# A change to a kernel

A Trainium2 kernel in raw Bass for eight cores. Each change is traced through the code before it is run; then its result is given, and at the end why.

## The inputs

The reference program's inputs, by name, type and shape, before any split over the cores:

~~~text
x: float32 [2, 2048, 512]
ctx_768: float32 [2, 77, 384]
L0_xattn_norm_g: float32 [512]
L0_xattn_norm_b: float32 [512]
L0_xattn_tnorm_g: float32 [384]
L0_xattn_tnorm_b: float32 [384]
L0_xattn_Wq: float32 [512, 512]
L0_xattn_bq: float32 [512]
L0_xattn_Wk: float32 [384, 512]
L0_xattn_bk: float32 [512]
L0_xattn_Wv: float32 [384, 512]
L0_xattn_bv: float32 [512]
L0_ffn_U1: float32 [512, 128]
L0_ffn_V1: float32 [128, 2048]
L0_ffn_b1: float32 [2048]
L0_ffn_U2: float32 [2048, 128]
L0_ffn_V2: float32 [128, 512]
L0_ffn_b2: float32 [512]
~~~

## The kernel

This version passes the check below. Parts that the changes do not touch are left out, as marked.

~~~python
from contextlib import ExitStack
import numpy as np
import concourse.bass as bass
from concourse import mybir
ALU = mybir.AluOpType
ACT = mybir.ActivationFunctionType
AX = mybir.AxisListType
F32 = mybir.dt.float32
F32R = mybir.dt.float32r
P = 128
CORES = 8
EPS = 1e-5
HEADS = 16
DMA = 16
VECS = (("ng", 4), ("nb", 4), ("tg", 3), ("tb", 3), ("bq", 4), ("bk", 4), ("b1", 16))
def xattn_ffn(nc, x, ctx, vecs, rows, Wq, Wk, Wv, U1, V1, U2, V2, out):
    TB, D = x.shape
    N, L = ctx.shape
    F = V1.shape[1]
    RANK = V2.shape[0]
    HD = D // HEADS
    DC, LC, FC, TT = D // P, L // P, F // P, TB // P
    J = P // HD
    G = HEADS // J
    TH = TB // 2
    FP = FC // 2
    SCALE = float(HD) ** -0.5
    RING = 3
    HOLD = 3
    assert TB == 512 and D == 512 and RANK == P and J == 4 and DC == G
    with ExitStack() as stack:
        def sb(name, shape, dt=F32):
            return stack.enter_context(nc.sbuf_tensor(name, shape, dt))
        def sem(name):
            return stack.enter_context(nc.semaphore(name))
# ... lines 36 to 50 left out
        qh = sb("qh", [P, G, TB], F32R)
        ql = sb("ql", [P, G, TB], F32R)
        kf = sb("kf", [P, G, N])
        kbd = sb("kbd", [P, G, J * N], F32R)
# ... lines 55 to 70 left out
        ident = sb("ident", [P, P])
# ... lines 72 to 93 left out
        for name, n in VECS:
            col[name] = vec[:, at:at + n]
            at += n
        quad = stack.enter_context(nc.psum_tensor("quad", [P, J, 512], F32))
        high = [stack.enter_context(nc.psum_tensor(f"bank{i}", [P, 512], F32))[:] for i in range(J, 8)]
        bank = [quad[:, i, :] for i in range(J)] + high
        ctx_bank, key_bank, val_bank, mean_bank = bank[5], bank[4], bank[6], bank[5]
        turn_bank = [bank[0:2], bank[4:6]]
        q_bank = [[bank[6], bank[7], bank[6], bank[7]], [bank[7], bank[6], bank[7], bank[6]]]
        max_bank = [bank[0:4], [bank[4], bank[5], bank[4], bank[5]]]
        turned_max = [bank[0], bank[7]]
        y_bank = [[bank[4], bank[5]], [bank[5], bank[0]]]
        sum_bank = [bank[6], bank[6]]
        yb_bank = [[bank[7], bank[4]], [bank[3], bank[0]]]
        back_bank = [[bank[1], bank[2]], [bank[5], bank[3]]]
        p_bank = [bank[7], bank[0]]
# ... lines 110 to 144 left out
        def half_cols(half):
            return slice(TH * half, TH * (half + 1))
        def tile_cols(t):
            return slice(P * t, P * (t + 1))
        block = stack.enter_context(nc.Block())
# ... lines 150 to 171 left out
            sp.wait_ge(out_done, DMA * TT)
        @block.tensor
        def _(pe):
            def warm_up(n):
                pe.wait_ge(ident_done, 1)
                for _ in range(n):
                    pe.matmul(bank[7][:, 0:P], ident[:], ident[:], start=True, stop=True)
            def turn_context():
                pe.wait_ge(ctx_norm, 1)
                for c in range(LC):
                    mm = pe.transpose(ctx_bank[:, N * c:N * (c + 1)], c_nrm[:, P * c:P * (c + 1)], ident[0:N, 0:N])
                mm.then_inc(ct_full, 1)
            def turn(t):
                half, i = divmod(t, 2)
                pe.wait_ge(norm_done, t + 1)
                if t == 2:
                    pe.wait_ge(ct_done, LC)
                    pe.wait_ge(kf_done, 1)
                for c in range(DC):
                    o = turn_bank[half][c // 2]
                    at = TH * (c % 2) + P * i
                    mm = pe.transpose(o[:, at:at + P], xn[:, t, P * c:P * (c + 1)], ident[:])
                    if c % 2 == 1:
                        mm.then_inc(xt_full, 1)
            def keys(c):
                pe.wait_ge(wk_in[c], DMA)
                pe.wait_ge(ct_done, c + 1)
                for g in range(G):
                    mm = pe.matmul(key_bank[:, N * g:N * (g + 1)], wk[:, c, P * g:P * (g + 1)], c_t[:, c, :],
                                   start=(c == 0 and g == 0), stop=(c == LC - 1 and g == G - 1))
                if c == LC - 1:
                    mm.then_inc(k_full, 1)
            def values(c):
                if c == 0:
                    pe.wait_ge(wv_in, DMA)
                    pe.wait_ge(q_lo, G - 1)
                mm = pe.matmul(val_bank[0:N, :], c_t[:, c, :], wv[:, c, :], start=(c == 0), stop=(c == LC - 1))
                if c == LC - 1:
                    mm.then_inc(v_full, 1)
            def mean_u1():
                pe.wait_ge(u1_sum, 1)
                pe.wait_ge(xth_done, DC)
                pe.wait_ge(xt_dve, 4)
                pe.matmul(mean_bank[:, 0:RANK], inv_d[:].to_broadcast([P, P]), u1_chunks[:], start=True,
                          stop=True).then_inc(mean_full, 1)
            def project_q(half, g):
                o = q_bank[half][g]
                n = G * half + g
# ... lines 220 to 223 left out
                if n >= 2:
                    pe.wait_ge(q_lo, G if n == G else n - 1)
                if half == 0:
                    for i, c in enumerate((0, 2, 1, 3)):
                        if g == 0:
                            pe.wait_ge(xt_dve if c >= 2 else xt_act, i // 2 + 1)
                        mm = pe.matmul(o[:, 0:TH], wq[:, g, P * c:P * (c + 1)], xt[:, c, 0:TH],
                                       start=(i == 0), stop=(i == DC - 1))
# ... lines 232 to 246 left out
            def max_pass(half, g, k):
                t, s = 2 * half + k, 2 * g + k
                pe.wait_ge(q_hi, G * half + g + 1)
                if half == 0 and s == 0:
                    pe.wait_ge(kbd_dve, 2)
                    pe.wait_ge(kbd_act, 2)
                if half == 1 and s == 0:
                    pe.wait_ge(u1_done, 1)
                deep = 4 if half == 0 else 2
                if s >= deep:
                    pe.wait_ge(max_done, 2 * G * half + s + 1 - deep)
                pe.matmul(max_bank[half][s % 4][:, 0:J * N], qh[:, g, tile_cols(t)], kbd[:, g, :],
                          start=True, stop=True).then_inc(max_full, 1)
            def turn_max(half):
                pe.wait_ge(max_done, 2 * G * (half + 1))
                if half == 1:
                    pe.wait_ge(q_lo, 2 * G)
                for k in range(2):
                    mm = pe.transpose(turned_max[half][:, P * k:P * (k + 1)], mneg[:, 2 * half + k, :], ident[:])
                mm.then_inc(mt_full, 1)
            def scores(half, pair):
                if half or pair:
                    pe.wait_ge(exp_done, G * half + 2 * pair)
                if pair == 0:
                    pe.wait_ge(mt_done, half + 1)
                    pe.wait_ge(q_lo, G * half + G)
                if half == 0 and pair == 0:
                    pe.wait_ge(select_done, 1)
# ... lines 275 to 291 left out
                mm.then_inc(sc_full, 1)
            def weights_values(half, g):
                pe.wait_ge(exp_done, G * half + (g + 1 if half == 0 or g < 2 else G))
                if half == 0 and g == 0:
                    pe.wait_ge(v_done, 1)
                    pe.wait_ge(ones_done, G)
                    pe.wait_ge(max_done, 4 * G)
                    pe.wait_ge(q_lo, 2 * G)
                if half == 1 and g == 0:
                    pe.wait_ge(rinv_done, 2)
                at = slice(TH * (g % 2), TH * (g % 2 + 1))
                for j in range(J):
                    hd = J * g + j
                    mm = pe.matmul(y_bank[half][g // 2][HD * j:HD * (j + 1), at], vs[:, HD * hd:HD * (hd + 1)],
                                   w[:, half, hd, :], start=True, stop=True)
                if g % 2:
                    mm.then_inc(y_full, 1)
                for j in range(J):
                    hd = J * g + j
                    mm = pe.matmul(sum_bank[half][HD * j:HD * (j + 1), 0:TH], ones[:, g, :], w[:, half, hd, :],
                                   start=(g == 0), stop=(g == G - 1))
                if g == G - 1:
                    mm.then_inc(sum_full, 1)
            def turn_y(half):
# ... lines 316 to 322 left out
                for k in range(2):
# ... lines 324 to 326 left out
                    mm.then_inc(yb_full, 1)
            def turn_back(t):
                half, k = divmod(t, 2)
                if half == 0:
                    pe.wait_ge(exp_done, 2 * G)
                pe.wait_ge(x1_done, t + 1)
                for c in range(DC):
                    mm = pe.transpose(back_bank[half][k][:, P * c:P * (c + 1)], x1[:, t, P * c:P * (c + 1)], ident[:])
                mm.then_inc(back_full, 1)
# ... lines 336 to 355 left out
            def hidden(half, pair):
                n = FP * half + pair
                if pair == 0:
                    pe.wait_ge(mid_hi, half + 1)
                if n == 0:
                    pe.wait_ge(v1_lo, 4)
                if n >= RING:
                    pe.wait_ge(gelu_done, 2 * (n + 1 - RING))
                for i in range(2):
                    cols = slice(P * (2 * pair + i), P * (2 * pair + i + 1))
                    o = h_bank[n % RING][:, TH * i:TH * (i + 1)]
                    pe.matmul(o, v1s[:, 0, cols], mid[:, 0, half_cols(half)], start=True, stop=False)
                    pe.matmul(o, v1s[:, 1, cols], mid[:, 0, half_cols(half)], start=False, stop=False)
                    if pair == 0:
                        pe.wait_ge(mid_done, half + 1)
                    mm = pe.matmul(o, v1s[:, 0, cols], mid[:, 1, half_cols(half)], start=False, stop=True)
                mm.then_inc(h_full, 1)
            def down2_hi(half, pair):
                n = FP * half + pair
                if half == 0:
                    pe.wait_ge(h_hi_act, pair + 1)
                else:
                    pe.wait_ge(h_hi_dve, pair + 1)
                if n == 0:
                    pe.wait_ge(u2_lo, 4)
                o = u2_bank[half][:, 0:TH]
                for i in range(2):
                    f = 2 * pair + i
                    for part in range(2):
                        pe.matmul(o, u2s[:, part, f, :], hs[0][:, n % HOLD, TH * i:TH * (i + 1)],
                                  start=(f == 0 and part == 0), stop=False)
            def down2_lo(half, pair):
                n = FP * half + pair
                o = u2_bank[half][:, 0:TH]
                pe.wait_ge(h_lo, n + 1)
                for i in range(2):
                    f = 2 * pair + i
                    mm = pe.matmul(o, u2s[:, 0, f, :], hs[1][:, n % HOLD, TH * i:TH * (i + 1)],
                                   start=False, stop=(f == FC - 1))
                mm.then_inc(h_used, 1)
            def up2(t):
# ... lines 397 to 400 left out
                pe.matmul(out_bank[t][:], mid2[:, 0, tile_cols(t)], v2s[:, 0, :], start=True, stop=False)
                pe.matmul(out_bank[t][:], mid2[:, 0, tile_cols(t)], v2s[:, 1, :], start=False, stop=False)
                pe.wait_ge(mid2_done, t + 1)
                pe.matmul(out_bank[t][:], mid2[:, 1, tile_cols(t)], v2s[:, 0, :], start=False, stop=True).then_inc(out_full, 1)
            warm_up(10)
            warm_up(1)
            turn_context()
            warm_up(1)
            warm_up(1)
            warm_up(1)
            warm_up(1)
            warm_up(1)
            keys(0)
            warm_up(1)
            keys(1)
            turn(0)
            turn(1)
            keys(2)
            project_q(0, 0)
            warm_up(1)
            project_q(0, 1)
            max_pass(0, 0, 0)
            project_q(0, 2)
            max_pass(0, 0, 1)
            turn(2)
            max_pass(0, 1, 0)
            max_pass(0, 1, 1)
            max_pass(0, 2, 0)
            turn(3)
            values(0)
            project_q(0, 3)
            max_pass(0, 2, 1)
            values(1)
            values(2)
            max_pass(0, 3, 0)
            mean_u1()
            max_pass(0, 3, 1)
            project_q(1, 0)
            project_q(1, 1)
            max_pass(1, 0, 0)
            turn_max(0)
            max_pass(1, 0, 1)
            project_q(1, 2)
            max_pass(1, 1, 0)
            scores(0, 0)
            max_pass(1, 1, 1)
            max_pass(1, 2, 0)
            project_q(1, 3)
            max_pass(1, 2, 1)
            max_pass(1, 3, 0)
            max_pass(1, 3, 1)
            scores(0, 1)
            turn_max(1)
            weights_values(0, 0)
            weights_values(0, 1)
            scores(1, 0)
            weights_values(0, 2)
            weights_values(0, 3)
            scores(1, 1)
            turn_y(0)
# ... lines 461 to 466 left out
            down1(0)
            spread_rstd(0)
            turn_y(1)
            hidden(0, 0)
            hidden(0, 1)
            hidden(0, 2)
            turn_back(2)
            hidden(0, 3)
            turn_back(3)
            hidden(0, 4)
            down2_hi(0, 0)
            down2_lo(0, 0)
            down2_hi(0, 1)
            hidden(0, 5)
            down2_lo(0, 1)
            down2_hi(0, 2)
            down2_lo(0, 2)
            down2_hi(0, 3)
            hidden(0, 6)
            down2_lo(0, 3)
            hidden(0, 7)
            down1(1)
            spread_rstd(1)
            down2_hi(0, 4)
            down2_lo(0, 4)
            down2_hi(0, 5)
            down2_lo(0, 5)
            down2_hi(0, 6)
            hidden(1, 0)
            hidden(1, 1)
            down2_lo(0, 6)
            hidden(1, 2)
            down2_hi(0, 7)
            hidden(1, 3)
            hidden(1, 4)
            down2_hi(1, 0)
            down2_lo(0, 7)
            down2_lo(1, 0)
            hidden(1, 5)
            down2_hi(1, 1)
            down2_lo(1, 1)
            hidden(1, 6)
            down2_hi(1, 2)
            down2_lo(1, 2)
            down2_hi(1, 3)
            down2_lo(1, 3)
            hidden(1, 7)
            up2(0)
            down2_hi(1, 4)
            down2_lo(1, 4)
            down2_hi(1, 5)
            down2_lo(1, 5)
            down2_hi(1, 6)
# ... lines 520 to 526 left out
        def _(act):
            def exp_table():
                act.wait_ge(consts, 1)
                act.activation(table[:], mhalf[:, 0:1], ACT.Exp)
            def gelu_table():
                act.activation(table[:], mhalf[:, 0:1], ACT.Gelu_apprx_tanh)
            def context():
                act.wait_ge(vec_in, DMA)
                act.wait_ge(ct_full, 1)
                for c in range(LC):
                    act.activation(c_t[:, c, :], ctx_bank[:, N * c:N * (c + 1)], ACT.Identity, bias=col["tb"][:, c:c + 1],
                                   scale=col["tg"][:, c:c + 1]).then_inc(ct_done, 1)
            def key_block(j):
                act.wait_ge(kh_done, 1)
                act.wait_ge(zeroed, 1)
                act.activation(kbd[HD * j:HD * (j + 1), :, N * j:N * (j + 1)], kh[HD * j:HD * (j + 1), :, :],
                               ACT.Copy).then_inc(kbd_act, 1)
            def turned():
                act.wait_ge(xt_full, 3)
                for c in range(2):
                    act.activation(xt[:, c, half_cols(0)], turn_bank[0][0][:, TH * c:TH * (c + 1)], ACT.Identity,
                                   bias=col["nb"][:, c:c + 1], scale=col["ng"][:, c:c + 1]).then_inc(xt_act, 1)
            def turned_hi(c):
                if c < 2:
                    act.wait_ge(xt_full, 7)
                else:
                    act.wait_ge(xt_dve, 4)
                act.activation(xth[:, c, :], turn_bank[1][c // 2][:, TH * (c % 2):TH * (c % 2 + 1)], ACT.Identity,
                               bias=col["nb"][:, c:c + 1], scale=col["ng"][:, c:c + 1]).then_inc(xth_done, 1)
            def query_weight_hi(g):
                act.wait_ge(wq_in[g], DMA)
                act.activation(wqs[:, 0, g, :], wq[:, g, :], ACT.Copy).then_inc(wq_hi, 1)
            def query(half, g):
                act.wait_ge(q_full, G * half + g + 1)
                act.activation(qh[:, g, half_cols(half)], q_bank[half][g][:, 0:TH], ACT.Identity,
                               bias=col["bq"][:, g:g + 1]).then_inc(q_hi, 1)
            def exponent(half, g):
                act.wait_ge(sc_full, 2 * half + g // 2 + 1)
                act.activation(w[:, half, J * g:J * (g + 1), :], quad[0:N, :, TH * (g % 2):TH * (g % 2 + 1)],
                               ACT.Exp).then_inc(exp_done, 1)
            def lift(half, i):
                act.wait_ge(y_full, 2 * half + i + 1)
                act.activation(yt[:, half, 2 * i:2 * i + 2, :], y_bank[half][i][:].rearrange("p (g t) -> p g t", g=2),
                               ACT.Copy).then_inc(yt_done, 1)
            def turned_back(t):
                half, k = divmod(t, 2)
                act.wait_ge(back_full, t + 1)
                if t == 0:
                    act.wait_ge(q_full, 2 * G)
                if t == 2:
                    act.wait_ge(p_full, 1)
                act.activation(xth[:, :, P * k:P * (k + 1)], back_bank[half][k][:].rearrange("p (c t) -> p c t", c=DC),
                               ACT.Copy).then_inc(x1t_done, 1)
            def down_weight_hi():
                act.wait_ge(u1_done, 1)
                act.activation(u1s[:, 0], u1[:], ACT.Copy).then_inc(u1_hi, 1)
            def copy_p(half):
                act.wait_ge(p_full, half + 1)
                act.activation(p_sb[:, half_cols(half)], p_bank[half][:, 0:TH], ACT.Copy).then_inc(p_copy, 1)
            def weight_hi(part):
                cols = slice(D * part, D * (part + 1))
                act.wait_ge(v1_in, DMA)
                act.activation(v1s[:, 0, cols], v1[:, cols], ACT.Copy).then_inc(v1_hi, 1)
            def weight3_hi():
                act.wait_ge(v2_in, DMA)
                act.activation(v2s[:, 0, :], v2[:], ACT.Copy).then_inc(v2_hi, 1)
            def weight2_hi(part):
                four = slice(4 * part, 4 * (part + 1))
                act.wait_ge(u2_in, DMA)
                act.wait_ge(q_full, G + part + 1)
                act.activation(u2s[:, 0, four, :], u2[:, four, :], ACT.Copy).then_inc(u2_hi, 1)
            def gelu(half, pair):
                n = FP * half + pair
                act.wait_ge(h_full, n + 1)
                if n >= 2:
                    act.wait_ge(h_lo, n - 1)
                for i in range(2):
                    f = 2 * pair + i
                    act.activation(h[:, n % 2, TH * i:TH * (i + 1)], h_bank[n % RING][:, TH * i:TH * (i + 1)],
                                   ACT.Gelu_apprx_tanh, bias=col["b1"][:, f:f + 1]).then_inc(gelu_done, 1)
            def round_h(pair):
                act.wait_ge(gelu_done, 2 * pair + 2)
                if pair >= HOLD:
                    act.wait_ge(h_used, pair + 1 - HOLD)
                act.activation(hs[0][:, pair % HOLD, :], h[:, pair % 2, :], ACT.Copy).then_inc(h_hi_act, 1)
            exp_table()
            context()
            query_weight_hi(0)
            turned()
            key_block(2)
            query(0, 0)
            key_block(3)
            query_weight_hi(1)
            query_weight_hi(2)
            query_weight_hi(3)
            query(0, 1)
            query(0, 2)
            turned_hi(0)
            turned_hi(1)
            turned_hi(2)
            turned_hi(3)
            query(0, 3)
            query(1, 0)
            query(1, 1)
            weight2_hi(0)
            weight2_hi(1)
            query(1, 2)
            weight_hi(0)
            exponent(0, 0)
            exponent(0, 1)
            query(1, 3)
            weight2_hi(2)
            weight_hi(1)
            exponent(0, 2)
            exponent(0, 3)
            lift(0, 0)
            weight3_hi()
            weight_hi(2)
            exponent(1, 0)
            exponent(1, 1)
            weight2_hi(3)
            lift(0, 1)
            exponent(1, 2)
            exponent(1, 3)
            lift(1, 0)
            weight_hi(3)
            down_weight_hi()
            turned_back(0)
            turned_back(1)
            lift(1, 1)
            copy_p(0)
            gelu_table()
            gelu(0, 0)
            round_h(0)
            gelu(0, 1)
            turned_back(2)
            round_h(1)
            gelu(0, 2)
            round_h(2)
            gelu(0, 3)
            round_h(3)
            gelu(0, 4)
            round_h(4)
            turned_back(3)
            gelu(0, 5)
            gelu(0, 6)
            round_h(5)
            copy_p(1)
            round_h(6)
            gelu(0, 7)
            round_h(7)
            gelu(1, 0)
            gelu(1, 1)
            gelu(1, 2)
            gelu(1, 3)
            gelu(1, 4)
            gelu(1, 5)
            gelu(1, 6)
            gelu(1, 7)
        @block.vector
        def _(dve):
            def select_sums():
                dve.wait_ge(ident_done, 1)
                dve.tensor_reduce(select_raw[:], ident[:].rearrange("p (j i) -> p i j", j=J)[:, 0:G, :], AX.X,
                                  ALU.add).then_inc(select_sum, 1)
            def context_stats():
                dve.wait_ge(ctx_in, DMA)
                dve.bn_stats(cst[:], c_raw[:]).then_inc(ctx_step, 1)
            def context_variance():
                dve.wait_ge(ctx_step, 1)
                dve.bn_aggr(cmv[:], cst[:]).then_inc(ctx_step, 1)
# ... lines 698 to 712 left out
            def keys_hi():
                dve.wait_ge(kf_done, 1)
                dve.tensor_copy(kh[:], kf[:]).then_inc(kh_done, 1)
            def key_block(j):
                dve.wait_ge(kh_done, 1)
                dve.wait_ge(zeroed, 1)
                dve.tensor_copy(kbd[HD * j:HD * (j + 1), :, N * j:N * (j + 1)],
                                kh[HD * j:HD * (j + 1), :, :]).then_inc(kbd_dve, 1)
# ... lines 721 to 723 left out
            def u1_centred():
                dve.wait_ge(mean_full, 1)
                dve.tensor_tensor(u1[:], u1[:], mean_bank[:, 0:RANK].unsqueeze(1).to_broadcast([P, DC, RANK]),
                                  ALU.subtract).then_inc(u1_done, 1)
            def values_out():
                dve.wait_ge(v_full, 1)
                dve.wait_ge(rowv_in, DMA)
                dve.tensor_tensor(vs[:], val_bank[0:N, :], row_v[:], ALU.add).then_inc(v_done, 1)
            def stats1(t):
                dve.wait_ge(x_in[t], DMA)
                dve.bn_stats(st1[:, t, :], xs[:, t, :]).then_inc(st1_done, 1)
            def aggregate1(t):
                dve.wait_ge(st1_done, t + 1)
                dve.bn_aggr(mv1[:, t, :], st1[:, t, :]).then_inc(mv1_done, 1)
            def variance1(t):
                dve.wait_ge(mv1_done, t + 1)
                dve.tensor_scalar(var1[:, t:t + 1], mv1[:, t, 1:2], 1.0 + EPS, EPS * EPS, ALU.mult, ALU.add).then_inc(ln1_var, 1)
            def normalise(t):
                dve.wait_ge(ln1_rstd, t + 1)
                dve.tensor_scalar(xn[:, t, :], xs[:, t, :], mv1[:, t, 0:1], rs1[:, t:t + 1], ALU.subtract,
                                  ALU.mult).then_inc(norm_done, 1)
            def turned(half):
                dve.wait_ge(xt_full, 4 * half + 4)
                for c in range(2, DC):
                    dve.tensor_scalar(xt[:, c, half_cols(half)], turn_bank[half][1][:, TH * (c - 2):TH * (c - 1)],
                                      col["ng"][:, c:c + 1], col["nb"][:, c:c + 1], ALU.mult, ALU.add).then_inc(xt_dve, 1)
            def turned_low(c):
                dve.wait_ge(xth_done, 2)
                dve.tensor_scalar(xt[:, c, TH:TB], turn_bank[1][0][:, TH * c:TH * (c + 1)],
                                  col["ng"][:, c:c + 1], col["nb"][:, c:c + 1], ALU.mult, ALU.add).then_inc(xt_dve, 1)
            def tokens_lo():
                dve.wait_ge(xth_done, DC)
                dve.wait_ge(xt_dve, 6)
                dve.tensor_tensor(xtl[:], xt[:, :, TH:TB], xth[:], ALU.subtract).then_inc(xtl_done, 1)
            def query_lo(half, g):
                n = G * half + g
                dve.wait_ge(q_hi, n + 1)
                dve.scalar_tensor_tensor(out=ql[:, g, half_cols(half)], in0=q_bank[half][g][:, 0:TH],
                                         scalar=col["bq"][:, g:g + 1], in1=qh[:, g, half_cols(half)], op0=ALU.add,
                                         op1=ALU.subtract).then_inc(q_lo, 1)
            def reduce_max(half, g, k):
                t, s = 2 * half + k, 2 * g + k
                if s == 0 and half == 0:
                    dve.wait_ge(zeroed, 2)
                dve.wait_ge(max_full, 2 * G * half + s + 1)
                dve.tensor_reduce(mneg[:, t, g:g + HD * (J - 1) + 1:HD],
                                  max_bank[half][s % 4][:, 0:J * N].rearrange("p (j n) -> p j n", j=J), AX.X, ALU.max,
                                  negate=True).then_inc(max_done, 1)
            def turned_max_copy(half):
                dve.wait_ge(mt_full, half + 1)
                dve.tensor_copy(mneg_t[:, half_cols(half)], turned_max[half][:, 0:TH]).then_inc(mt_done, 1)
            def sums_copy(half):
                dve.wait_ge(sum_full, half + 1)
                dve.tensor_copy(sums[:, half, :], sum_bank[half][:, 0:TH]).then_inc(sums_done, 1)
            def invert(half):
                dve.wait_ge(sb_full, half + 1)
                for k in range(2):
                    dve.reciprocal(rinv[:, 2 * half + k, :].rearrange("p (g j) -> p g j", j=J),
                                   sum_bank[half][:, P * k:P * (k + 1)].rearrange("p (j i) -> p i j", j=J)[:, 0:G, :]).then_inc(rinv_done, 1)
            def divide(t):
                half, k = divmod(t, 2)
                dve.wait_ge(rinv_done, t + 1)
                dve.wait_ge(yb_full, t + 1)
                dve.tensor_tensor(y[:, t, :].rearrange("p (h d) -> p h d", d=HD),
                                  yb_bank[half][k][:].rearrange("p (h d) -> p h d", d=HD),
                                  rinv[:, t, :].unsqueeze(2).to_broadcast([P, HEADS, HD]), ALU.mult).then_inc(div_done, 1)
            def residual(t):
                dve.wait_ge(div_done, t + 1)
                dve.tensor_tensor(x1[:, t, :], xs[:, t, :], y[:, t, :], ALU.add).then_inc(x1_done, 1)
            def stats2(t):
                dve.wait_ge(x1_done, t + 1)
                dve.bn_stats(st2[:, t, :], x1[:, t, :]).then_inc(st2_done, 1)
            def aggregate2(t):
                dve.wait_ge(st2_done, t + 1)
                dve.bn_aggr(mv2[:, t, :], st2[:, t, :]).then_inc(mv2_done, 1)
            def back_lo(t):
                half, k = divmod(t, 2)
                dve.wait_ge(x1t_done, t + 1)
                dve.tensor_tensor(xtl[:, :, P * k:P * (k + 1)], back_bank[half][k][:].rearrange("p (c t) -> p c t", c=DC),
                                  xth[:, :, P * k:P * (k + 1)], ALU.subtract).then_inc(x1l_done, 1)
            def variance2(half):
                two = slice(2 * half, 2 * half + 2)
                dve.wait_ge(mv2_done, 2 * half + 2)
                dve.tensor_scalar(var2[:, two], mv2[:, two, 1], EPS, None, ALU.add).then_inc(ln2_var, 1)
            def middle(half):
                cols = half_cols(half)
                dve.wait_ge(p_copy, half + 1)
                dve.wait_ge(rsb_full, half + 1)
                dve.tensor_tensor(mid_f[:, cols], rsb_bank[half][:, 0:TH], p_sb[:, cols], ALU.mult).then_inc(mid_f_done, 1)
            def middle_hi(half):
                cols = half_cols(half)
                dve.wait_ge(mid_f_done, half + 1)
                dve.tensor_copy(mid[:, 0, cols], mid_f[:, cols]).then_inc(mid_hi, 1)
            def middle_lo(half):
                cols = half_cols(half)
                dve.wait_ge(mid_hi, half + 1)
                dve.tensor_tensor(mid[:, 1, cols], mid_f[:, cols], mid[:, 0, cols], ALU.subtract).then_inc(mid_done, 1)
            def split_hi(pair):
                n = FP + pair
                dve.wait_ge(gelu_done, 2 * n + 2)
                dve.wait_ge(h_used, n + 1 - HOLD)
                dve.tensor_copy(hs[0][:, n % HOLD, :], h[:, n % 2, :]).then_inc(h_hi_dve, 1)
            def split(half, pair):
                n = FP * half + pair
                dve.wait_ge(h_hi_dve if half else h_hi_act, pair + 1)
                dve.tensor_tensor(hs[1][:, n % HOLD, :], h[:, n % 2, :], hs[0][:, n % HOLD, :],
                                  ALU.subtract).then_inc(h_lo, 1)
            def middle2(t):
                half = t // 2
                dve.wait_ge(h_used, FP * (half + 1))
                at = P * (t % 2)
                dve.tensor_copy(mid2[:, 0, tile_cols(t)], u2_bank[half][:, at:at + P]).then_inc(mid2_hi, 1)
            def middle2_lo(t):
                at = P * (t % 2)
                dve.wait_ge(mid2_hi, t + 1)
                dve.tensor_tensor(mid2[:, 1, tile_cols(t)], u2_bank[t // 2][:, at:at + P], mid2[:, 0, tile_cols(t)],
                                  ALU.subtract).then_inc(mid2_done, 1)
            def result(t):
                dve.wait_ge(x1b_done, t + 1)
                dve.wait_ge(out_full, t + 1)
                dve.tensor_tensor(xo[:, t, :], out_bank[t][:], x1b[:, t, :], ALU.add).then_inc(out_sum, 1)
            context_stats()
            context_variance()
            context_eps()
            stats1(0)
            context_normalise()
            aggregate1(0)
            stats1(1)
            variance1(0)
            key_bias()
            normalise(0)
            aggregate1(1)
            variance1(1)
            normalise(1)
            turned(0)
            keys_out()
            keys_hi()
            key_block(0)
            stats1(2)
            key_block(1)
            aggregate1(2)
            query_lo(0, 0)
            variance1(2)
            stats1(3)
            aggregate1(3)
            normalise(2)
            variance1(3)
            select_sums()
            query_lo(0, 1)
            reduce_max(0, 0, 0)
            normalise(3)
            query_lo(0, 2)
            reduce_max(0, 0, 1)
            reduce_max(0, 1, 0)
            turned(1)
            u1_sums()
            turned_low(0)
            turned_low(1)
            reduce_max(0, 1, 1)
            reduce_max(0, 2, 0)
            query_lo(0, 3)
            tokens_lo()
            values_out()
            reduce_max(0, 2, 1)
            u1_centred()
            reduce_max(0, 3, 0)
            reduce_max(0, 3, 1)
            query_lo(1, 0)
            reduce_max(1, 0, 0)
            turned_max_copy(0)
            reduce_max(1, 0, 1)
            query_lo(1, 1)
            reduce_max(1, 1, 0)
            query_lo(1, 2)
            reduce_max(1, 1, 1)
            reduce_max(1, 2, 0)
            reduce_max(1, 2, 1)
            query_lo(1, 3)
            reduce_max(1, 3, 0)
            reduce_max(1, 3, 1)
            turned_max_copy(1)
            sums_copy(0)
            invert(0)
            divide(0)
            divide(1)
            residual(0)
            residual(1)
            stats2(0)
            stats2(1)
            aggregate2(0)
            sums_copy(1)
            aggregate2(1)
            variance2(0)
            back_lo(0)
            back_lo(1)
            middle(0)
            middle_hi(0)
            invert(1)
            middle_lo(0)
            divide(2)
            residual(2)
            divide(3)
            residual(3)
            split(0, 0)
            stats2(2)
            aggregate2(2)
            split(0, 1)
            stats2(3)
            aggregate2(3)
            variance2(1)
            split(0, 2)
            split(0, 3)
            split(0, 4)
            split(0, 5)
            back_lo(2)
            back_lo(3)
            middle(1)
            middle_hi(1)
            middle_lo(1)
            split(0, 6)
            split(0, 7)
            split_hi(0)
            split(1, 0)
            split_hi(1)
            split(1, 1)
            middle2(0)
            split_hi(2)
            middle2(1)
            split(1, 2)
            split_hi(3)
            split(1, 3)
            split_hi(4)
            split(1, 4)
            middle2_lo(0)
            split_hi(5)
            split(1, 5)
            split_hi(6)
            split(1, 6)
            split_hi(7)
            middle2_lo(1)
            split(1, 7)
            result(0)
            middle2(2)
            middle2(3)
            middle2_lo(2)
            middle2_lo(3)
# ... lines 970 to 973 left out
        def _(pool):
            def constants():
                pool.memset(mhalf[:], -0.5).then_inc(consts, 1)
                pool.memset(ident[:], 0.0).then_inc(consts, 1)
                pool.memset(inv_d[:], 1.0 / D)
            def identity():
                pool.wait_ge(consts, 2)
                pool.affine_select(out=ident[:], in_=ident[:], compare_op=ALU.not_equal, fill=1.0, base=0,
                                   pattern=[[-1, P]], channel_multiplier=1).then_inc(ident_done, 1)
            def clear_keys():
                pool.memset(kbd[:].bitcast(F32), 0.0).then_inc(zeroed, 1)
            def clear_maxima():
                pool.memset(mneg[:], 0.0).then_inc(zeroed, 1)
# ... lines 987 to 989 left out
            def rstd1(t):
                pool.wait_ge(ln1_var, t + 1)
                pool.tensor_tensor(rs1[:, t:t + 1], var1[:, t:t + 1], mhalf[:, 0:1], ALU.pow).then_inc(ln1_rstd, 1)
            def rstd2(half):
                two = slice(2 * half, 2 * half + 2)
                pool.wait_ge(ln2_var, half + 1)
                pool.tensor_tensor(rs2[:, two], var2[:, two], mhalf[:], ALU.pow).then_inc(ln2_rstd, 1)
            def ones_columns():
                pool.memset(ones[:], 0.0).then_inc(zeroed, 1)
                pool.wait_ge(zeroed, 3)
                for g in range(G):
                    pool.memset(ones[:, g, g:g + 1], 1.0).then_inc(ones_done, 1)
            def selector():
                pool.wait_ge(select_sum, 1)
                pool.tensor_copy(select[:], select_raw[:].unsqueeze(2).to_broadcast([P, G, N])).then_inc(select_done, 1)
            def keys_lo():
                pool.wait_ge(kh_done, 1)
                pool.tensor_tensor(kl[:], kf[:], kh[:], ALU.subtract).then_inc(kl_done, 1)
            def down_weight_lo():
                pool.wait_ge(u1_hi, 1)
                pool.tensor_tensor(u1s[:, 1], u1[:], u1s[:, 0], ALU.subtract).then_inc(u1_lo, 1)
            def query_weight_lo(g):
                pool.wait_ge(wq_hi, g + 1)
                pool.tensor_tensor(wqs[:, 1, g, :], wq[:, g, :], wqs[:, 0, g, :], ALU.subtract).then_inc(wq_lo, 1)
            def weight_lo(part):
                cols = slice(D * part, D * (part + 1))
                pool.wait_ge(v1_hi, part + 1)
                pool.tensor_tensor(v1s[:, 1, cols], v1[:, cols], v1s[:, 0, cols], ALU.subtract).then_inc(v1_lo, 1)
            def weight3_lo():
                pool.wait_ge(v2_hi, 1)
                pool.tensor_tensor(v2s[:, 1, :], v2[:], v2s[:, 0, :], ALU.subtract).then_inc(v2_lo, 1)
            def weight2_lo(part):
                four = slice(4 * part, 4 * (part + 1))
                pool.wait_ge(u2_hi, part + 1)
                pool.tensor_tensor(u2s[:, 1, four, :], u2[:, four, :], u2s[:, 0, four, :], ALU.subtract).then_inc(u2_lo, 1)
            def bias2(t):
                if t == 0:
                    pool.wait_ge(rowo_in, DMA)
                pool.wait_ge(x1_done, t + 1)
                pool.tensor_tensor(x1b[:, t, :], x1[:, t, :], row_o[:], ALU.add).then_inc(x1b_done, 1)
            constants()
            identity()
            context_rstd()
            rstd1(0)
            clear_keys()
            rstd1(1)
            query_weight_lo(0)
            rstd1(2)
            clear_maxima()
            rstd1(3)
            ones_columns()
            query_weight_lo(1)
            keys_lo()
            query_weight_lo(2)
            selector()
            weight2_lo(0)
            query_weight_lo(3)
            weight_lo(0)
            weight2_lo(1)
            down_weight_lo()
            weight3_lo()
            weight2_lo(2)
            weight_lo(1)
            weight_lo(2)
            bias2(0)
            weight2_lo(3)
            weight_lo(3)
            rstd2(0)
            bias2(1)
            rstd2(1)
            bias2(2)
            bias2(3)
def build():
    nc = bass.Bass("TRN2", target_bir_lowering=False, num_devices=CORES)
    shapes = [("x", (512, 512)), ("ctx", (77, 384)), ("vecs", (P, sum(n for _, n in VECS))), ("rows", (1, 1024)),
              ("Wq", (4, P, 512)), ("Wk", (P, 3, 512)), ("Wv", (P, 3, 512)), ("U1", (P, 4, 128)), ("V1", (P, 2048)),
              ("U2", (P, 16, 128)), ("V2", (P, 512))]
    args = [nc.dram_tensor(f"in_{n}", s, F32, kind="ExternalInput").ap() for n, s in shapes]
    args.append(nc.dram_tensor("out", (512, 512), F32, kind="ExternalOutput").ap())
    xattn_ffn(nc, *args)
    return nc
def kernel(**inputs):
# ... lines 1072 to 1075 left out
    B, T, D = x.shape
    per_batch = CORES // B
    TB = T // per_batch
# ... lines 1079 to 1097 left out
~~~

## The check

Each version is built for the chip and then run in the instruction-level simulator with its race detector on. The run must end, and the outputs must be finite and agree with the reference within bounds. A version can fail by a data race, a semaphore race, a deadlock, NaN or inf, wrong values, a read of memory that it has not written, or a refusal by the build. The simulator fills memory that was never written with NaN and refuses most reads of bytes that still belong to an earlier tile. The race detector takes semaphore waits and drains, with what follows from them, as order. Queue order serves between TensorE's matmuls and transposes, except in the row-tile case below; on another engine it does not order a compute instruction's write after an earlier compute instruction's read, whatever the distance. It also counts as data races, when nothing orders them, two engines on one PSUM bank and 32-partition quadrant, reads included; two matmuls from different row tiles of one tiling mode into one bank and quadrant; and two Pool instructions in which different Q7 cores both read or both write the same 16 partitions, the cores being counted from each operand's start partition. A wait on an engine's compute instruction covers its earlier compute instructions. Most reads of SBUF or PSUM bytes last written under another tensor's name are refused, padding included.

## Change 1, to the kernel above

~~~diff
--- before.py
+++ after.py
@@ -97,10 +97,10 @@
         quad = stack.enter_context(nc.psum_tensor("quad", [P, J, 512], F32))
         high = [stack.enter_context(nc.psum_tensor(f"bank{i}", [P, 512], F32))[:] for i in range(J, 8)]
         bank = [quad[:, i, :] for i in range(J)] + high
-        ctx_bank, key_bank, val_bank, mean_bank = bank[5], bank[4], bank[6], bank[5]
+        ctx_bank, key_bank, val_bank, mean_bank = bank[5], bank[4], bank[7], bank[5]
         turn_bank = [bank[0:2], bank[4:6]]
-        q_bank = [[bank[6], bank[7], bank[6], bank[7]], [bank[7], bank[6], bank[7], bank[6]]]
-        max_bank = [bank[0:4], [bank[4], bank[5], bank[4], bank[5]]]
+        q_bank = [[bank[7], bank[6], bank[7], bank[6]], [bank[6], bank[7], bank[6], bank[7]]]
+        max_bank = [2 * bank[0:4], 3 * bank[4:6] + 2 * [bank[5]]]
         turned_max = [bank[0], bank[7]]
         y_bank = [[bank[4], bank[5]], [bank[5], bank[0]]]
         sum_bank = [bank[6], bank[6]]
@@ -175,7 +175,7 @@
             def warm_up(n):
                 pe.wait_ge(ident_done, 1)
                 for _ in range(n):
-                    pe.matmul(bank[7][:, 0:P], ident[:], ident[:], start=True, stop=True)
+                    pe.matmul(bank[2][:, 0:P], ident[:], ident[:], start=True, stop=True)
             def turn_context():
                 pe.wait_ge(ctx_norm, 1)
                 for c in range(LC):
@@ -252,10 +252,10 @@
                     pe.wait_ge(kbd_act, 2)
                 if half == 1 and s == 0:
                     pe.wait_ge(u1_done, 1)
-                deep = 4 if half == 0 else 2
+                deep = 4 if half == 0 else 2 if s < 6 else 1
                 if s >= deep:
                     pe.wait_ge(max_done, 2 * G * half + s + 1 - deep)
-                pe.matmul(max_bank[half][s % 4][:, 0:J * N], qh[:, g, tile_cols(t)], kbd[:, g, :],
+                pe.matmul(max_bank[half][s][:, 0:J * N], qh[:, g, tile_cols(t)], kbd[:, g, :],
                           start=True, stop=True).then_inc(max_full, 1)
             def turn_max(half):
                 pe.wait_ge(max_done, 2 * G * (half + 1))
@@ -295,8 +295,10 @@
                 if half == 0 and g == 0:
                     pe.wait_ge(v_done, 1)
                     pe.wait_ge(ones_done, G)
+                    pe.wait_ge(max_done, 2 * G + 5)
+                    pe.wait_ge(q_lo, 2 * G - 1)
+                if half == 0 and g == 2:
                     pe.wait_ge(max_done, 4 * G)
-                    pe.wait_ge(q_lo, 2 * G)
                 if half == 1 and g == 0:
                     pe.wait_ge(rinv_done, 2)
                 at = slice(TH * (g % 2), TH * (g % 2 + 1))
@@ -404,54 +406,54 @@
                 pe.matmul(out_bank[t][:], mid2[:, 1, tile_cols(t)], v2s[:, 0, :], start=False, stop=True).then_inc(out_full, 1)
             warm_up(10)
             warm_up(1)
+            warm_up(1)
+            warm_up(1)
             turn_context()
             warm_up(1)
             warm_up(1)
             warm_up(1)
             warm_up(1)
-            warm_up(1)
+            turn(0)
             keys(0)
             warm_up(1)
             keys(1)
-            turn(0)
             turn(1)
             keys(2)
             project_q(0, 0)
-            warm_up(1)
             project_q(0, 1)
             max_pass(0, 0, 0)
             project_q(0, 2)
+            turn(2)
             max_pass(0, 0, 1)
-            turn(2)
             max_pass(0, 1, 0)
             max_pass(0, 1, 1)
             max_pass(0, 2, 0)
             turn(3)
+            max_pass(0, 2, 1)
+            project_q(0, 3)
             values(0)
-            project_q(0, 3)
-            max_pass(0, 2, 1)
             values(1)
+            mean_u1()
             values(2)
             max_pass(0, 3, 0)
-            mean_u1()
             max_pass(0, 3, 1)
             project_q(1, 0)
             project_q(1, 1)
             max_pass(1, 0, 0)
+            max_pass(1, 0, 1)
             turn_max(0)
-            max_pass(1, 0, 1)
             project_q(1, 2)
             max_pass(1, 1, 0)
+            max_pass(1, 1, 1)
             scores(0, 0)
-            max_pass(1, 1, 1)
             max_pass(1, 2, 0)
+            max_pass(1, 2, 1)
             project_q(1, 3)
-            max_pass(1, 2, 1)
             max_pass(1, 3, 0)
+            scores(0, 1)
             max_pass(1, 3, 1)
-            scores(0, 1)
+            weights_values(0, 0)
             turn_max(1)
-            weights_values(0, 0)
             weights_values(0, 1)
             scores(1, 0)
             weights_values(0, 2)
@@ -470,47 +472,47 @@
             hidden(0, 0)
             hidden(0, 1)
             hidden(0, 2)
+            hidden(0, 3)
+            down2_hi(0, 0)
             turn_back(2)
-            hidden(0, 3)
-            turn_back(3)
             hidden(0, 4)
-            down2_hi(0, 0)
             down2_lo(0, 0)
             down2_hi(0, 1)
             hidden(0, 5)
             down2_lo(0, 1)
+            turn_back(3)
+            hidden(0, 6)
             down2_hi(0, 2)
             down2_lo(0, 2)
-            down2_hi(0, 3)
-            hidden(0, 6)
-            down2_lo(0, 3)
-            hidden(0, 7)
             down1(1)
             spread_rstd(1)
+            down2_hi(0, 3)
+            down2_lo(0, 3)
             down2_hi(0, 4)
             down2_lo(0, 4)
+            hidden(0, 7)
             down2_hi(0, 5)
+            hidden(1, 0)
+            hidden(1, 1)
             down2_lo(0, 5)
             down2_hi(0, 6)
-            hidden(1, 0)
-            hidden(1, 1)
             down2_lo(0, 6)
             hidden(1, 2)
             down2_hi(0, 7)
+            down2_lo(0, 7)
             hidden(1, 3)
             hidden(1, 4)
             down2_hi(1, 0)
-            down2_lo(0, 7)
             down2_lo(1, 0)
-            hidden(1, 5)
             down2_hi(1, 1)
             down2_lo(1, 1)
+            down2_hi(1, 2)
+            hidden(1, 5)
+            down2_lo(1, 2)
             hidden(1, 6)
-            down2_hi(1, 2)
-            down2_lo(1, 2)
             down2_hi(1, 3)
+            hidden(1, 7)
             down2_lo(1, 3)
-            hidden(1, 7)
             up2(0)
             down2_hi(1, 4)
             down2_lo(1, 4)
@@ -611,71 +613,71 @@
                 act.activation(hs[0][:, pair % HOLD, :], h[:, pair % 2, :], ACT.Copy).then_inc(h_hi_act, 1)
             exp_table()
             context()
-            query_weight_hi(0)
             turned()
             key_block(2)
+            key_block(3)
             query(0, 0)
-            key_block(3)
-            query_weight_hi(1)
-            query_weight_hi(2)
-            query_weight_hi(3)
             query(0, 1)
             query(0, 2)
+            query_weight_hi(0)
+            query_weight_hi(1)
             turned_hi(0)
+            query_weight_hi(2)
             turned_hi(1)
+            query(0, 3)
             turned_hi(2)
             turned_hi(3)
-            query(0, 3)
+            weight_hi(0)
             query(1, 0)
+            query_weight_hi(3)
             query(1, 1)
-            weight2_hi(0)
-            weight2_hi(1)
+            weight3_hi()
             query(1, 2)
-            weight_hi(0)
             exponent(0, 0)
             exponent(0, 1)
             query(1, 3)
-            weight2_hi(2)
+            down_weight_hi()
             weight_hi(1)
+            weight2_hi(0)
+            weight_hi(2)
+            weight2_hi(1)
             exponent(0, 2)
             exponent(0, 3)
             lift(0, 0)
-            weight3_hi()
-            weight_hi(2)
+            weight_hi(3)
             exponent(1, 0)
             exponent(1, 1)
-            weight2_hi(3)
+            weight2_hi(2)
             lift(0, 1)
             exponent(1, 2)
             exponent(1, 3)
-            lift(1, 0)
-            weight_hi(3)
-            down_weight_hi()
             turned_back(0)
             turned_back(1)
+            gelu_table()
+            weight2_hi(3)
+            lift(1, 0)
             lift(1, 1)
             copy_p(0)
-            gelu_table()
             gelu(0, 0)
             round_h(0)
             gelu(0, 1)
-            turned_back(2)
             round_h(1)
             gelu(0, 2)
+            gelu(0, 3)
+            turned_back(2)
             round_h(2)
-            gelu(0, 3)
             round_h(3)
+            turned_back(3)
             gelu(0, 4)
             round_h(4)
-            turned_back(3)
             gelu(0, 5)
+            copy_p(1)
+            round_h(5)
             gelu(0, 6)
-            round_h(5)
-            copy_p(1)
             round_h(6)
             gelu(0, 7)
+            gelu(1, 0)
             round_h(7)
-            gelu(1, 0)
             gelu(1, 1)
             gelu(1, 2)
             gelu(1, 3)
@@ -767,7 +769,7 @@
                     dve.wait_ge(zeroed, 2)
                 dve.wait_ge(max_full, 2 * G * half + s + 1)
                 dve.tensor_reduce(mneg[:, t, g:g + HD * (J - 1) + 1:HD],
-                                  max_bank[half][s % 4][:, 0:J * N].rearrange("p (j n) -> p j n", j=J), AX.X, ALU.max,
+                                  max_bank[half][s][:, 0:J * N].rearrange("p (j n) -> p j n", j=J), AX.X, ALU.max,
                                   negate=True).then_inc(max_done, 1)
             def turned_max_copy(half):
                 dve.wait_ge(mt_full, half + 1)
@@ -844,14 +846,15 @@
                 dve.tensor_tensor(xo[:, t, :], out_bank[t][:], x1b[:, t, :], ALU.add).then_inc(out_sum, 1)
             context_stats()
             context_variance()
+            select_sums()
             context_eps()
             stats1(0)
+            aggregate1(0)
             context_normalise()
-            aggregate1(0)
-            stats1(1)
             variance1(0)
             key_bias()
             normalise(0)
+            stats1(1)
             aggregate1(1)
             variance1(1)
             normalise(1)
@@ -859,8 +862,8 @@
             keys_out()
             keys_hi()
             key_block(0)
+            key_block(1)
             stats1(2)
-            key_block(1)
             aggregate1(2)
             query_lo(0, 0)
             variance1(2)
@@ -868,38 +871,37 @@
             aggregate1(3)
             normalise(2)
             variance1(3)
-            select_sums()
             query_lo(0, 1)
             reduce_max(0, 0, 0)
             normalise(3)
-            query_lo(0, 2)
             reduce_max(0, 0, 1)
             reduce_max(0, 1, 0)
+            reduce_max(0, 1, 1)
+            query_lo(0, 2)
             turned(1)
+            turned_low(0)
             u1_sums()
-            turned_low(0)
             turned_low(1)
-            reduce_max(0, 1, 1)
-            reduce_max(0, 2, 0)
             query_lo(0, 3)
             tokens_lo()
+            reduce_max(0, 2, 0)
             values_out()
+            u1_centred()
             reduce_max(0, 2, 1)
-            u1_centred()
             reduce_max(0, 3, 0)
             reduce_max(0, 3, 1)
             query_lo(1, 0)
             reduce_max(1, 0, 0)
+            reduce_max(1, 0, 1)
             turned_max_copy(0)
-            reduce_max(1, 0, 1)
             query_lo(1, 1)
             reduce_max(1, 1, 0)
-            query_lo(1, 2)
             reduce_max(1, 1, 1)
             reduce_max(1, 2, 0)
+            query_lo(1, 2)
             reduce_max(1, 2, 1)
+            reduce_max(1, 3, 0)
             query_lo(1, 3)
-            reduce_max(1, 3, 0)
             reduce_max(1, 3, 1)
             turned_max_copy(1)
             sums_copy(0)
@@ -909,58 +911,58 @@
             residual(0)
             residual(1)
             stats2(0)
+            aggregate2(0)
             stats2(1)
-            aggregate2(0)
-            sums_copy(1)
             aggregate2(1)
             variance2(0)
             back_lo(0)
             back_lo(1)
+            sums_copy(1)
             middle(0)
+            invert(1)
             middle_hi(0)
-            invert(1)
             middle_lo(0)
             divide(2)
+            divide(3)
             residual(2)
-            divide(3)
+            stats2(2)
+            split(0, 0)
+            split(0, 1)
             residual(3)
-            split(0, 0)
-            stats2(2)
             aggregate2(2)
-            split(0, 1)
             stats2(3)
+            split(0, 2)
             aggregate2(3)
             variance2(1)
-            split(0, 2)
             split(0, 3)
             split(0, 4)
-            split(0, 5)
             back_lo(2)
             back_lo(3)
             middle(1)
+            split(0, 5)
             middle_hi(1)
             middle_lo(1)
             split(0, 6)
+            split_hi(0)
             split(0, 7)
-            split_hi(0)
             split(1, 0)
             split_hi(1)
+            split_hi(2)
             split(1, 1)
             middle2(0)
-            split_hi(2)
-            middle2(1)
+            middle2_lo(0)
             split(1, 2)
             split_hi(3)
+            middle2(1)
+            middle2_lo(1)
             split(1, 3)
             split_hi(4)
             split(1, 4)
-            middle2_lo(0)
             split_hi(5)
             split(1, 5)
             split_hi(6)
             split(1, 6)
             split_hi(7)
-            middle2_lo(1)
             split(1, 7)
             result(0)
             middle2(2)
@@ -1030,34 +1032,34 @@
             constants()
             identity()
             context_rstd()
+            clear_keys()
             rstd1(0)
-            clear_keys()
             rstd1(1)
-            query_weight_lo(0)
             rstd1(2)
             clear_maxima()
             rstd1(3)
-            ones_columns()
+            query_weight_lo(0)
             query_weight_lo(1)
-            keys_lo()
+            weight_lo(0)
             query_weight_lo(2)
             selector()
-            weight2_lo(0)
+            keys_lo()
             query_weight_lo(3)
-            weight_lo(0)
-            weight2_lo(1)
-            down_weight_lo()
             weight3_lo()
-            weight2_lo(2)
+            ones_columns()
             weight_lo(1)
             weight_lo(2)
+            weight_lo(3)
+            weight2_lo(0)
+            weight2_lo(1)
+            weight2_lo(2)
+            down_weight_lo()
+            rstd2(0)
             bias2(0)
+            bias2(1)
             weight2_lo(3)
-            weight_lo(3)
-            rstd2(0)
-            bias2(1)
+            bias2(2)
             rstd2(1)
-            bias2(2)
             bias2(3)
 def build():
     nc = bass.Bass("TRN2", target_bir_lowering=False, num_devices=CORES)
~~~

### Trace

1. Hunks in order.
- Bank tables: `val_bank` 6→7. `q_bank` swaps 6 and 7. `max_bank` gets eight entries per half: 0,1,2,3,0,1,2,3 and 4,5,4,5,4,5,5,5.
- `warm_up` writes bank 2 instead of 7.
- `max_pass`: `deep` becomes 4 / 2 / 1, index `s` replaces `s % 4`.
- `weights_values`: at (0,0) `max_done` 13 and `q_lo` 7; `max_done` 16 moves to (0,2).
- PE order: `turn`, `values`, `mean_u1`, `turn_max`, `scores`, `hidden`, `down2_*`, `turn_back`, `down1(1)`.
- ACT order: weight splits, `turned_hi`, `turned_back`, `lift`, `gelu`, `round_h`.
- `reduce_max` index `s`; DVE order throughout; Pool order throughout.

2. Are the lists legal? `bank` is a Python list, so `2 * bank[0:4]` has 8 entries and `3 * bank[4:6] + 2 * [bank[5]]` has 6+2=8. `s` runs 0..7, and writer and reader use the same index. Closed. No buffer grows.

3. Reuse in half 1. s=2 uses bank 4 and waits `max_done` 8+2+1-2=9, the reduce of s=0. s=5 uses bank 5 and waits 12, covering s=3. s=6 uses bank 5, last used by s=5, and waits 8+6+1-1=14, the reduce of s=5. s=7 waits 15, the reduce of s=6. Every reuse is ordered. Half 0 keeps depth 4 on four banks.

4. First use of those banks. Bank 0 at s=0 was read by ACT `turned`; `q_hi` 1 comes after it on ACT. Bank 1 was read by DVE `turned(0)`, and `kbd_dve` 2 covers it. Bank 2 carries warm-up output only, from the same engine; the last `warm_up` precedes all max passes, and `turn(0)` uses banks 0 and 1. In half 1, banks 4 and 5 were read by `turned_hi` (before `query(1,0)`, hence `q_hi` 5) and by DVE up to `u1_centred` (`u1_done`). Closed.

5. Banks 6 and 7. n=0..7 now use 7,6,7,6,6,7,6,7. n=2 waits `q_lo` 1, n=3 waits 2, n=4 waits 4 because n=3 shares bank 6. n=6 waits 5, covering n=4; n=7 waits 6, covering n=5. `values(0)` waits `q_lo` 3, the read of n=2 in bank 7. n=5 then overwrites `val_bank`; its `v_done` guard would be in left-out `project_q` lines. The old table had the same n=5 on the value bank, and `values_out` still precedes `u1_centred`, so this relation is a pure 6/7 rename.

6. Are the weakened waits in `weights_values(0, 0)` enough? It writes bank 4 and bank 6. Bank 4's last max pass is s=4; its reduce makes `max_done` 8+5=13, which is the wait. Passes s=5..7 are on bank 5. Bank 6's last query is n=6, read by `query_lo(1, 2)`, `q_lo` 7, itself after `q_hi` 7. (0,1) touches the same banks. (0,2) writes bank 5 after `max_done` 16. `turn_max(1)` sits between, on bank 7, after `q_lo` 8. It does not clear bits of the open sum group in bank 6.

7. Does early PE/DVE/ACT order close a cycle? `turn(0)` needs `norm_done` 1; `normalise(0)` needs Pool `rstd1(0)`, after `clear_keys`, which waits for nothing. `turn(2)` needs `kf_done` and `norm_done` 3; of the query counts, DVE needs only `q_hi` 1 before `normalise(2)`. `reduce_max(0,1,1)` before `query_lo(0,2)` needs `max_full` 4, and PE gets there without `q_lo` 3. `turned_hi(0)` waits `xt_full` 7, `turned_hi(2)` waits `xt_dve` 4 from `turned(1)`, and `turned_low` waits `xth_done` 2, so bank 4 and bank 5 readers stay apart. `mean_u1` waits `xth_done` 4 and `xt_dve` 4, then writes bank 5 between two value matmuls on bank 7. No cycle.

8. Scores region. `turned_max_copy(0)` follows `reduce_max(1,0,1)`; PE issues `max_pass(1,0,1)` before `turn_max(0)`. `scores(0,0)` waits `mt_done` 1, after all half-0 reads of banks 0..3. `max_pass(1,3,0)` needs `q_hi` 8, from `query(1,3)` after `exponent(0,1)`, whose scores came earlier. `max_pass(1,3,1)` waits 15, before `query_lo(1,3)` is demanded by `turn_max(1)`. Closed.

9. Weight splits. Could `project_q(1, g)` starve? ACT does `query_weight_hi(3)` after `query(1,0)`, so a wait for all four at g=0 would deadlock. Its waits are left out. The old Pool order put `query_weight_lo(3)` behind `weight2_lo(0)`, hence behind `query(1,1)`, so the passing code cannot wait for `wq_lo` 4 at g=0 or 1. Whether some `wq_hi` count or a DMA issue condition for `v1_in` is there is unseen. Pool's `weight_lo(0)` needs `v1_hi` 1, now before `query(1,0)`. `ones_columns` needs `wq_hi` 4 and `v2_hi`, both before `exponent(0,0)`. The `zeroed` counts stay: keys 1, maxima 2, ones 3. `v1_lo` and `u2_lo` parts keep order 0..3.

10. `turned_back(0)` before `lift(1, 0)`. It needs `back_full` 1 and `q_full` 8; `x1_done` depends on `lift(0,1)`, which is earlier. PE lines 461 to 466 are left out; `turn_y(1)` is printed after `down1(0)`, so nothing printed needs the half-1 lifts first. `turned_back(2)` still waits `p_full` 1. `sums_copy(1)` after `back_lo(1)` still precedes `middle(0)` and `invert(1)`, and `invert(1)` precedes `middle_lo(0)`, which `hidden(0,0)` waits for through `mid_done`. So the earlier `down2_hi(0,0)` is still behind that bank-6 read.

11. Feed-forward ring, half 0. `hidden(0,3)` waits `gelu_done` 2. `gelu(0,3)` waits `h_lo` 2, given by `round_h(1)` and `split(0,1)`. `round_h(3)` waits `h_used` 1; `down2_lo(0,0)` follows `hidden(0,4)`, which waits `gelu_done` 4. `turned_back(3)` before `gelu(0,4)` needs `turn_back(3)`, behind `hidden(0,5)` with `gelu_done` 6 and `h_lo` 2: available, and `residual(3)` comes after `split(0,1)`. `down1(1)` comes after `down2_lo(0,2)`; `back_lo(3)` needs `split(0,4)`, thus `round_h(4)` with `h_used` 2. `round_h(5)` needs `h_used` 3: issued before `down1(1)`. No cycle.

12. The turn to half 1. `gelu(1,0)` before `round_h(7)`: n=8 writes slot 0 after `h_lo` 7, and n=7 sits in slot 1. `split_hi(0)` before `split(0,7)` waits `gelu_done` 18 and `h_used` 6; `down2_lo(0,5)` follows `hidden(1,1)`, which waits 14. `gelu(1,1)` waits `h_lo` 8, protecting slot 1. `split_hi(2)` before `split(1,1)` waits `gelu_done` 22 (`gelu(1,2)` needs `h_lo` 9, done) and `h_used` 8; it writes hs slot 1, not slot 0 of n=9. The last `hidden(1,7)` waits 26: `gelu(1,4)` needs `h_lo` 11, before `down2_lo(1,3)`. `middle2(0)` needs `h_used` 8, and each `middle2_lo` follows its `mid2_hi`. Closed.

13. No fault was found. The riskiest new access is `weights_values(0, 0)` into bank 4 while max passes may remain open, closed by `pe.wait_ge(max_done, 2 * G + 5)` together with the table that keeps s=5..7 on bank 5. Left-out waits in `project_q` and the loads leave a small deadlock risk. The forecast is a pass.

Verdict before the run: it passes the check (chance of passing: 88 in 100).

### Result

The version passed the check.

## Why change 1 passed

A near version deadlocked:

~~~text
DeadlockException: Deadlock detected!
simulate(): machine quiescent with 5 timeline(s) still parked — deadlock:
  Core 0: PE waits for PL, PL waits for ACT, ACT waits for PE.
  Core 0: PE is stuck at I-368 (EventSemaphore, just before kernel.py:307): ones_done (Sem124) is 0 and must be >= 4. PL I-1388 (Memset, kernel.py:1003) would add 1, but comes 6 instructions after I-1382, where PL is stuck; 3 more instructions would add to it.
  Core 0: PL is stuck at I-1382 (EventSemaphore, just before kernel.py:1012): u1_hi (Sem182) is 0 and must be >= 1. ACT I-955 (Activation, kernel.py:584) would add 1, but comes 18 instructions after I-937, where ACT is stuck.
[cut]
~~~

From that version to this one:

~~~diff
--- before.py
+++ after.py
@@ -637,4 +637,5 @@
             exponent(0, 1)
             query(1, 3)
+            down_weight_hi()
             weight_hi(1)
             weight2_hi(0)
@@ -651,5 +652,4 @@
             exponent(1, 2)
             exponent(1, 3)
-            down_weight_hi()
             turned_back(0)
             turned_back(1)
@@ -1046,5 +1046,4 @@
             keys_lo()
             query_weight_lo(3)
-            down_weight_lo()
             weight3_lo()
             ones_columns()
@@ -1055,4 +1054,5 @@
             weight2_lo(1)
             weight2_lo(2)
+            down_weight_lo()
             rstd2(0)
             bias2(0)
~~~

The reordered queues could most easily have broken where Pool's `ones_columns()` meets PE. `weights_values(0, 0)` executes `pe.wait_ge(ones_done, G)`, which needs 4, so nothing ahead of `ones_columns()` on Pool may depend on PE work after that point.

The near version had `down_weight_lo()` ahead of `ones_columns()`, and its `pool.wait_ge(u1_hi, 1)` needed `down_weight_hi()`, which ACT issued after `exponent(1, 3)`. The message shows all three ends: PE with `ones_done` 0 of 4, Pool with `u1_hi` 0 of 1, and ACT 18 instructions before the activation. Counting back from I-955 gives the `y_full` wait of `lift(0, 0)`, which needs PE's `weights_values(0, 1)`.

This version places `down_weight_lo()` after `ones_columns()`. The ACT-side inputs of Pool's earlier calls end with `weight3_hi()`, before `exponent(0, 0)`. It also places `down_weight_hi()` after `query(1, 3)`, before `lift(0, 0)`; its `u1_done` comes from `u1_centred()`, which `max_pass(1, 0, 0)` already waits for. By the code, either move alone cuts this cycle (not run).

The deciding rule comes from the code and the message: a wait holds everything behind it on its engine's queue. The original kernel was protected by `ones_columns()` standing well before `down_weight_lo()`.

On a chip. No chip run of this version is shown, and a pass in the simulator leaves that open.

The trace in hindsight. The forecast was right. Step 9 decided it: it puts `wq_hi` 4 and `v2_hi` before `exponent(0, 0)`, so Pool reaches `ones_columns()` in time. It never names `down_weight_lo()` or `down_weight_hi()`, the pair that deadlocked in the near version, and step 13 ranks a bank reuse first. 

Steps 5 and 9 rest partly on left-out `project_q` lines. Step 10 rests on left-out `down1` and `turn_y`, and on unprinted bank tables for its claim about `down2_hi(0,0)`. The result settles these doubts for the simulator: no deadlock over the `project_q` waits or the moved weight splits, and no reported race when n=5 takes over the value bank.

To carry over. When calls are reordered on several engines' queues, follow each moved wait back to its producer, and check that no producer stands behind a wait that needs a call now queued after the moved one. Here that means tracing `ones_done`, `u1_hi` and `y_full` together across Pool, ACT and PE.
